# A change to a kernel

A Trainium2 kernel in Tile for eight cores. Each change is traced through the code before it is run; then its result is given, and at the end why.

## The inputs

From the reference program:

~~~python
kernel_name = 'mk_decoder_postln_d1_seqx_r8_faa8b7'
~~~

The reference program's inputs, by name, type and shape, before any split over the cores:

~~~text
x: bfloat16 [8, 256, 128]
ctx_1024: bfloat16 [8, 256, 128]
L0_attn_ln_w: bfloat16 [128]
L0_attn_ln_b: bfloat16 [128]
L0_attn_W_in: bfloat16 [128, 580]
L0_attn_dt_bias: bfloat16 [4]
L0_attn_A_log: bfloat16 [4]
L0_attn_D: bfloat16 [4]
L0_attn_rms_w: bfloat16 [256]
L0_attn_W_out: bfloat16 [256, 128]
L0_xattn_Wq: bfloat16 [128, 128]
L0_xattn_bq: bfloat16 [128]
L0_xattn_Wk: bfloat16 [128, 128]
L0_xattn_bk: bfloat16 [128]
L0_xattn_Wv: bfloat16 [128, 128]
L0_xattn_bv: bfloat16 [128]
L0_xattn_Wo: bfloat16 [128, 128]
L0_xattn_bo: bfloat16 [128]
L0_ffn_gate_kernel: bfloat16 [128, 8]
L0_ffn_w0: bfloat16 [8, 128, 512]
L0_ffn_w1: bfloat16 [8, 128, 512]
L0_ffn_wo: bfloat16 [8, 512, 128]
~~~

## The kernel

This version passes the check below.

~~~python
import numpy as np
import ml_dtypes
from concourse import bass, mybir
F32 = mybir.dt.float32
BF16 = mybir.dt.bfloat16
AF = mybir.ActivationFunctionType
ALU = mybir.AluOpType
PSUM = bass.MemoryType.PSUM
def input_shard_spec():
    return {
        "x": (("core_a", "core_b", "hbm"), None, None),
        "ctx_1024": (("core_a", "core_b", "hbm"), None, None),
    }
C_ID, C_SL, C_U, C_NG, C_HM, C_HB, C_TB, C_TC, C_END = 0, 128, 256, 384, 512, 516, 532, 788, 1044
def _consts():
    c = np.zeros((128, C_END), np.float32)
    i = np.arange(128)
    c[:, C_ID:C_ID + 128] = np.eye(128)
    c[:, C_SL:C_SL + 128] = i[:, None] > i[None, :]
    c[:, C_U:C_U + 128] = i[:, None] <= i[None, :]
    c[:, C_NG:C_NG + 128] = -30000.0 * (i[:, None] > i[None, :])
    t = np.arange(256, dtype=np.float32)
    inv = (1.0 / 10000.0 ** (np.arange(0, 16, 2, dtype=np.float32) / 16.0)).astype(np.float32)
    ang = t[None, :] * inv[:, None]
    cos = np.ones((32, 256), np.float32)
    sin = np.zeros((32, 256), np.float32)
    cos[0:16:2] = np.cos(ang)
    cos[1:16:2] = np.cos(ang)
    sin[0:16:2] = -np.sin(ang)
    sin[1:16:2] = np.sin(ang)
    c[:, C_TB:C_TB + 256] = 0.5 * np.concatenate([cos, sin, cos, sin], 0)
    c[:, C_TC:C_TC + 256] = 0.5 * np.concatenate([cos, cos, sin, sin], 0)
    for j in range(4):
        c[:, C_HM + j] = ((i // 8) % 4) == j
    c[:, C_HB:C_HB + 16] = (i[:, None] // 8) == np.arange(16)[None, :]
    return c.astype(ml_dtypes.bfloat16)
def kernel(tc, ins, outs):
    nc = tc.nc
    V, S, G, T, SP = nc.vector, nc.scalar, nc.gpsimd, nc.tensor, nc.sync
    out = outs[0]
    ctab = nc.inline_tensor(_consts(), name="ktab")
    with tc.sbuf_pool(name="sb", bufs=1) as sb:
        def st(shape, dt, name):
            return sb.tile(shape, dt, name=name)
        _ms = tc.manual_schedule()
        _ms.__enter__()
        x_sb = st([128, 2, 128], BF16, "x_sb")
        cst = st([128, C_END], BF16, "cst")
        WX = st([128, 580], BF16, "WX")
        lnw = st([128, 1], BF16, "lnw")
        lnb = st([128, 1], BF16, "lnb")
        brow = st([128, 260], BF16, "brow")
        e0 = st([128, 128], BF16, "e0")
        alog = st([128, 4], BF16, "alog")
        dsk = st([128, 4], BF16, "dsk")
        ctx = st([128, 2, 128], BF16, "ctx")
        wr = st([128, 4, 128], BF16, "wr")
        bq = st([128, 1], BF16, "bq")
        bk = st([128, 1], BF16, "bk")
        boc = st([128, 1], BF16, "boc")
        rmsw = st([128, 2], BF16, "rmsw")
        wout = st([128, 2, 128], BF16, "wout")
        gate = st([128, 8], BF16, "gate")
        w0 = st([128, 8, 512], BF16, "w0")
        w1 = st([128, 8, 512], BF16, "w1")
        wo = st([128, 8, 4, 128], BF16, "wo")
        def col(v):
            return v[:].rearrange("(p a) -> p a", a=1)
        def row(v):
            return v[:].rearrange("(a p) -> a p", a=1)
        V.memset(brow[:], 0.0)
        SP.dma_start(out=x_sb[:], in_=ins["x"][0].rearrange("(t p) d -> p t d", p=128))
        S.dma_start(out=WX[:], in_=ins["L0_attn_W_in"][:, :])
        SP.dma_start(out=cst[:, 0:C_TB], in_=ctab[:, 0:C_TB])
        S.dma_start(out=alog[:], in_=ins["L0_attn_A_log"][:].partition_broadcast(128))
        SP.dma_start(out=lnw[:], in_=col(ins["L0_attn_ln_w"]))
        S.dma_start(out=lnb[:], in_=col(ins["L0_attn_ln_b"]))
        SP.dma_start(out=brow[0:1, 0:4], in_=row(ins["L0_attn_dt_bias"]))
        SP.dma_start(out=cst[:, C_TB:], in_=ctab[:, C_TB:])
        SP.dma_start(out=dsk[:], in_=ins["L0_attn_D"][:].partition_broadcast(128))
        SP.dma_start(out=ctx[:], in_=ins["ctx_1024"][0].rearrange("(t p) d -> p t d", p=128))
        for i, nm in enumerate(("Wk", "Wv", "Wq", "Wo")):
            SP.dma_start(out=wr[:, i, :], in_=ins["L0_xattn_" + nm][:, :])
        SP.dma_start(out=wout[:], in_=ins["L0_attn_W_out"][:, :].rearrange("(c p) d -> p c d", p=128))
        SP.dma_start(out=rmsw[:], in_=ins["L0_attn_rms_w"][:].rearrange("(c p) -> p c", p=128))
        SP.dma_start(out=bk[:], in_=col(ins["L0_xattn_bk"]))
        SP.dma_start(out=brow[0:1, 4:132], in_=row(ins["L0_xattn_bv"]))
        SP.dma_start(out=bq[:], in_=col(ins["L0_xattn_bq"]))
        SP.dma_start(out=gate[:], in_=ins["L0_ffn_gate_kernel"][:, :])
        SP.dma_start(out=brow[0:1, 132:260], in_=row(ins["L0_xattn_bo"]))
        SP.dma_start(out=boc[:], in_=col(ins["L0_xattn_bo"]))
        for q in range(4):
            e2 = slice(2 * q, 2 * q + 2)
            SP.dma_start(out=w0[:, e2, :], in_=ins["L0_ffn_w0"][e2].rearrange("e d f -> d e f"))
            SP.dma_start(out=w1[:, e2, :], in_=ins["L0_ffn_w1"][e2].rearrange("e d f -> d e f"))
            SP.dma_start(out=wo[:, e2], in_=ins["L0_ffn_wo"][e2].rearrange("e (p c) d -> p e c d", p=128))
        ident = cst[:, C_ID:C_ID + 128]
        SLm = cst[:, C_SL:C_SL + 128]
        Um = cst[:, C_U:C_U + 128]
        NGm = cst[:, C_NG:C_NG + 128]
        ones = st([128, 128], BF16, "ones")
        V.memset(ones[:], 1.0)
        wz = st([128, 512], BF16, "wz")
        V.memset(wz[:], 0.0)
        nhalf = st([128, 2], F32, "nhalf")
        V.memset(nhalf[:], -0.5)
        ebase = st([128, 4], F32, "ebase")
        V.memset(ebase[:], float(np.float32(np.e)))
        V.memset(e0[:], 0.0)
        V.memset(e0[0:1, :], 1.0)
        mean1 = st([128, 128], BF16, "mean1")
        V.memset(mean1[:], 1.0 / 128)
        Vt = st([128, 2, 16, 9], BF16, "Vt")
        V.memset(Vt[:], 1.0)
        warm = st([128, 4], F32, "warm")
        S.activation(out=warm[:, 0:1], in_=nhalf[:, 0:1], func=AF.Softplus)
        def powh(dst, src):
            G.tensor_tensor(out=dst, in0=src, in1=nhalf[:, 0:dst.shape[1]], op=ALU.pow)
        bsts = {}
        def ln_a(src, eps, nm):
            bst = st([128, 6], F32, nm + "_st")
            mv = st([128, 2], F32, nm + "_mv")
            rs = st([128, 1], F32, nm + "_rs")
            V.bn_stats(out=bst[:], in_=src)
            V.bn_aggr(out=mv[:], in_=bst[:])
            V.tensor_scalar(out=rs[:], in0=mv[:, 1:2], scalar1=eps, scalar2=None, op0=ALU.add)
            powh(rs[:], rs[:])
            return mv, rs
        def norm(dst, src, mv, rs):
            V.tensor_scalar(out=dst, in0=src, scalar1=mv[:, 0:1], scalar2=rs[:], op0=ALU.subtract, op1=ALU.mult)
        OT = st([128, 2, 128], BF16, "OT")
        QT = st([128, 2, 128], BF16, "QT")
        Kx = st([128, 4, 256], BF16, "Kx")
        x1b = st([128, 2, 128], BF16, "x1b")
        y1 = st([128, 2, 128], F32, "y1")
        wT = st([128, 4, 128], BF16, "wT")
        Gc = st([128, 8], F32, "Gc")
        Gcb = st([128, 8], BF16, "Gcb")
        WG = st([128, 8], BF16, "WG")
        lgx = st([128, 2, 8], F32, "lgx")
        y1T = st([128, 2, 128], F32, "y1T")
        mv2, rs2 = [None, None], [None, None]
        isq8 = float(1.0 / np.sqrt(np.float32(8.0)))
        with tc.psum_pool(name="pP", bufs=1) as pP, tc.sbuf_pool(name="mw", bufs=4) as mw:
            pools = {}
            pAm = tc.psum_pool(name="pA", bufs=1)
            pools["a"] = pAm.__enter__()
            def ps(bank, shape, dt=F32, name="p"):
                return (pools["a"] if bank in "ABCD" else pP).tile(shape, dt, tag="bank" + bank, name=name)
            hTp = ps("A", [128, 256], BF16, "hTp")
            dtp = ps("B", [128, 2, 4], F32, "dtp")
            bcp = ps("C", [128, 2, 256], F32, "bcp")
            xp = ps("D", [128, 2, 256], F32, "xp")
            zp = ps("E", [128, 2, 256], F32, "zp")
            sg = [None, None, ps("F", [128, 4, 128], F32, "sg2")]
            def pe_warm(bank, n):
                w_ = ps(bank, [128, 512], F32, "wup")
                for _ in range(n):
                    T.matmul(w_[:], lhsT=ones[:], rhs=wz[:], start=True, stop=True)
            pe_warm("H", 8)
            bst = st([128, 2, 6], F32, "l1_st")
            mv1 = st([128, 2, 2], F32, "l1_mv")
            rs1 = st([128, 2], F32, "l1_rs")
            for t in range(2):
                V.bn_stats(out=bst[:, t, :], in_=x_sb[:, t, :])
            for t in range(2):
                V.bn_aggr(out=mv1[:, t, :], in_=bst[:, t, :])
            V.tensor_scalar(out=rs1[:], in0=mv1[:, :, 1], scalar1=1e-6, scalar2=None, op0=ALU.add)
            powh(rs1[:], rs1[:])
            aneg = st([128, 4], F32, "aneg")
            G.tensor_tensor(out=aneg[:], in0=ebase[:], in1=alog[:], op=ALU.pow)
            b_lhs = st([128, 2, 128], BF16, "b_lhs")
            for i in range(2):
                wsl = WX[:, 512 + 32 * i:544 + 32 * i]
                pr = wsl.rearrange("p (a b) -> p a b", b=2)
                if i == 0:
                    dst = b_lhs[:, 0, :].rearrange("p (r s k) -> p s r k", r=2, s=2)
                else:
                    dst = b_lhs[:, 1, :].rearrange("p (s r k) -> p s r k", r=2, s=2)
                V.tensor_copy(out=dst[:, 0], in_=wsl.unsqueeze(1).to_broadcast([128, 2, 32]))
                dsw = dst[:, 1].rearrange("p r (a b) -> p r a b", b=2)
                for b in range(2):
                    V.tensor_copy(out=dsw[:, :, :, b], in_=pr[:, :, 1 - b].unsqueeze(1).to_broadcast([128, 2, 16]))
            x2x = st([128, 2, 128], F32, "x2x")
            S.activation(out=x2x[:], in_=x_sb[:], func=AF.Copy, scale=2.0)
            xn = st([128, 2, 128], BF16, "xn")
            hT = st([128, 256], BF16, "hT")
            for t in range(2):
                V.tensor_scalar(out=xn[:, t, :], in0=x_sb[:, t, :], scalar1=mv1[:, t, 0:1], scalar2=rs1[:, t:t + 1],
                                op0=ALU.subtract, op1=ALU.mult)
                T.transpose(hTp[:, t * 128:(t + 1) * 128], xn[:, t, :], ident)
            V.tensor_scalar(out=hT[:], in0=hTp[:], scalar1=lnw[:], scalar2=lnb[:], op0=ALU.mult, op1=ALU.add)
            sg[0] = ps("A", [128, 4, 128], F32, "sg0")
            for t in range(2):
                T.matmul(dtp[:, t, :], lhsT=hT[:, t * 128:(t + 1) * 128], rhs=WX[:, 576:580], start=True, stop=False)
                T.matmul(dtp[:, t, :], lhsT=e0[:], rhs=brow[:, 0:4], start=False, stop=True)
            for i in range(2):
                T.matmul(bcp[:, i, :], lhsT=b_lhs[:, i, :], rhs=hT[:], start=True, stop=True)
            for t in range(2):
                T.matmul(xp[:, t, :], lhsT=hT[:, t * 128:(t + 1) * 128], rhs=WX[:, 256:512], start=True, stop=True)
            for c in range(2):
                T.matmul(zp[:, c, :], lhsT=WX[:, c * 128:(c + 1) * 128], rhs=hT[:], start=True, stop=True)
            dt = st([128, 2, 4], F32, "dt")
            S.activation(out=dt[:], in_=dtp[:], func=AF.Softplus)
            S.activation(out=warm[:, 1:2], in_=nhalf[:, 0:1], func=AF.Exp)
            sg[1] = ps("B", [128, 4, 128], F32, "sg1")
            ab = st([128, 2, 4], BF16, "ab")
            V.scalar_tensor_tensor(out=ab[:], in0=dt[:], scalar=-1.0, in1=aneg[:].unsqueeze(1).to_broadcast([128, 2, 4]),
                                   op0=ALU.mult, op1=ALU.mult)
            AU = st([128, 2, 4, 128], BF16, "AU")
            for t in range(2):
                V.tensor_tensor(out=AU[:, t], in0=Um.unsqueeze(1).to_broadcast([128, 4, 128]),
                                in1=ab[:, t, :].unsqueeze(2).to_broadcast([128, 4, 128]), op=ALU.mult)
            dth = st([128, 2, 4], F32, "dth")
            V.tensor_scalar(out=dth[:], in0=dt[:], scalar1=0.5, scalar2=None, op0=ALU.mult)
            idD = st([128, 4, 128], BF16, "idD")
            dskf = st([128, 4], F32, "dskf")
            G.tensor_scalar(out=dskf[:], in0=dsk[:], scalar1=0.5, scalar2=None, op0=ALU.mult)
            for h in range(4):
                G.tensor_scalar(out=idD[:, h, :], in0=ident, scalar1=dskf[:, h:h + 1], scalar2=None, op0=ALU.mult)
            woutw = st([128, 2, 128], BF16, "woutw")
            for c in range(2):
                G.tensor_scalar(out=woutw[:, c, :], in0=wout[:, c, :], scalar1=rmsw[:, c:c + 1], scalar2=16.0,
                                op0=ALU.mult, op1=ALU.mult)
            hmf = st([128, 4], F32, "hmf")
            bkm = st([128, 4], F32, "bkm")
            G.tensor_copy(out=hmf[:], in_=cst[:, C_HM:C_HM + 4])
            G.tensor_scalar(out=bkm[:], in0=hmf[:], scalar1=bk[:], scalar2=None, op0=ALU.mult)
            identf = st([128, 128], F32, "identf")
            G.tensor_copy(out=identf[:], in_=ident)
            for i in range(2):
                T.matmul(sg[i][:], lhsT=ident, rhs=NGm.unsqueeze(1).to_broadcast([128, 4, 128]), start=True, stop=False)
                T.matmul(sg[i][:], lhsT=SLm, rhs=AU[:, i], start=False, stop=True)
            tb = st([128, 2, 256], BF16, "tb")
            S.activation(out=tb[:], in_=bcp[:], func=AF.Tanh, scale=0.5)
            PBC = st([128, 2, 256], BF16, "PBC")
            V.scalar_tensor_tensor(out=PBC[:], in0=tb[:], scalar=1.0, in1=bcp[:], op0=ALU.add, op1=ALU.mult)
            V.tensor_tensor(out=PBC[:], in0=PBC[:], in1=cst[:, C_TB:C_TB + 512].rearrange("p (a b) -> p a b", a=2), op=ALU.mult)
            gp = ps("C", [128, 3, 128], F32, "gp")
            T.matmul(gp[:, 0, :], lhsT=PBC[:, 0, 0:128], rhs=PBC[:, 1, 0:128], start=True, stop=True)
            T.matmul(gp[:, 1, :], lhsT=PBC[:, 0, 128:256], rhs=PBC[:, 1, 128:256], start=True, stop=True)
            T.matmul(gp[:, 2, :], lhsT=PBC[:, 0, 0:128], rhs=PBC[:, 1, 128:256], start=True, stop=True)
            T.matmul(sg[2][:], lhsT=SLm, rhs=ab[:, 0, :].unsqueeze(2).to_broadcast([128, 4, 128]), start=True, stop=False)
            T.matmul(sg[2][:], lhsT=ones[:], rhs=AU[:, 1], start=False, stop=True)
            pe_warm("A", 2)
            tx = st([128, 2, 256], BF16, "tx")
            tz = st([128, 2, 256], BF16, "tz")
            sz = st([128, 2, 256], BF16, "sz")
            Px = st([128, 2, 256], BF16, "Px")
            Xc = st([128, 2, 256], BF16, "Xc")
            L = st([128, 3, 4, 128], BF16, "L")
            M = st([128, 3, 4, 128], BF16, "M")
            gs = st([128, 2, 128], BF16, "gs")
            S.activation(out=L[:, 0], in_=sg[0][:], func=AF.Exp)
            S.activation(out=tx[:], in_=xp[:], func=AF.Tanh, scale=0.5)
            S.activation(out=tz[:], in_=zp[:], func=AF.Tanh, scale=0.5)
            S.activation(out=L[:, 1], in_=sg[1][:], func=AF.Exp)
            def mkP(t):
                V.scalar_tensor_tensor(out=Px[:, t], in0=tx[:, t], scalar=1.0, in1=xp[:, t], op0=ALU.add, op1=ALU.mult)
                G.tensor_tensor(out=Xc[:, t].rearrange("p (h d) -> p h d", h=4), in0=Px[:, t].rearrange("p (h d) -> p h d", h=4),
                                in1=dth[:, t, :].unsqueeze(2).to_broadcast([128, 4, 64]), op=ALU.mult)
            def mkM(i):
                g_ = gp[:, 0, :] if i == 0 else gs[:, i - 1, :]
                V.tensor_tensor(out=M[:, i], in0=L[:, i], in1=g_.unsqueeze(1).to_broadcast([128, 4, 128]), op=ALU.mult)
            def mkz(t):
                s_ = slice(t * 128, t * 128 + 128)
                V.scalar_tensor_tensor(out=sz[:, :, s_], in0=tz[:, :, s_], scalar=1.0, in1=zp[:, :, s_], op0=ALU.add, op1=ALU.mult)
            mkP(0)
            mkM(0)
            S.copy(out=gs[:], in_=gp[:, 1:3, :])
            S.activation(out=L[:, 2], in_=sg[2][:], func=AF.Exp)
            mkz(0)
            mkP(1)
            wTp = ps("G", [128, 4, 128], BF16, "wTp")
            for i in range(4):
                T.transpose(wTp[:, i, :], wr[:, i, :], ident)
            S.copy(out=wT[:], in_=wTp[:])
            yz = st([128, 2, 2, 128], BF16, "yz")
            sq = st([128, 2, 2, 128], BF16, "sq")
            x1T = st([128, 2, 128], BF16, "x1T")
            yp, op_, ss_, rr = [None] * 2, [None] * 2, [None] * 2, [None] * 2
            def ystage(lt):
                yp[lt] = ps("AF"[lt], [128, 2, 128], F32, f"yp{lt}")
                for h in range(4):
                    dst = yp[lt][64 * (h % 2):64 * (h % 2) + 64, h // 2, :]
                    hs = slice(h * 64, h * 64 + 64)
                    T.matmul(dst, lhsT=Px[:, lt, hs], rhs=idD[:, h, :], start=True, stop=False)
                    if lt == 0:
                        T.matmul(dst, lhsT=Xc[:, 0, hs], rhs=M[:, 0, h, :], start=False, stop=True)
                    else:
                        T.matmul(dst, lhsT=Xc[:, 1, hs], rhs=M[:, 1, h, :], start=False, stop=False)
                        T.matmul(dst, lhsT=Xc[:, 0, hs], rhs=M[:, 2, h, :], start=False, stop=True)
            def yzstage(lt):
                V.tensor_tensor(out=yz[:, lt], in0=sz[:, :, lt * 128:(lt + 1) * 128], in1=yp[lt][:], op=ALU.mult)
                V.tensor_tensor(out=sq[:, lt], in0=yz[:, lt], in1=yz[:, lt], op=ALU.mult)
                ss_[lt] = ps("CA"[lt], [128, 1], F32, f"ss{lt}")
                op_[lt] = ps("BG"[lt], [128, 128], F32, f"op{lt}")
                for c in range(2):
                    T.matmul(ss_[lt][:], lhsT=sq[:, lt, c, :], rhs=ones[:, 0:1], start=(c == 0), stop=(c == 1))
                for c in range(2):
                    T.matmul(op_[lt][:, 0:128], lhsT=yz[:, lt, c, :], rhs=woutw[:, c, :], start=(c == 0), stop=(c == 1))
            def rms(lt):
                rr[lt] = st([128, 1], F32, f"rr{lt}")
                V.tensor_scalar(out=rr[lt][:], in0=ss_[lt][:], scalar1=4e-6 * 256, scalar2=None, op0=ALU.add)
                powh(rr[lt][:], rr[lt][:])
            def y1stage(lt):
                V.scalar_tensor_tensor(out=y1[:, lt, :], in0=op_[lt][:, 0:128], scalar=rr[lt][:], in1=x2x[:, lt, :],
                                       op0=ALU.mult, op1=ALU.add)
            def ln2(lt):
                mv2[lt], rs2[lt] = ln_a(y1[:, lt, :], 1e-5, f"l2{lt}")
            def x1norm(lt):
                norm(x1b[:, lt, :], y1[:, lt, :], mv2[lt], rs2[lt])
            def x1stage(lt):
                x1Tp = ps("AF"[lt], [128, 128], BF16, f"x1Tp{lt}")
                T.transpose(x1Tp[:], x1b[:, lt, :], ident)
                V.tensor_copy(out=x1T[:, lt], in_=x1Tp[:])
            def qstage(lt):
                qp = ps("BG"[lt], [128, 128], F32, f"qp{lt}")
                T.matmul(qp[:], lhsT=wT[:, 2, :], rhs=x1T[:, lt], start=True, stop=True)
                V.tensor_scalar(out=QT[:, lt], in0=qp[:], scalar1=bq[:], scalar2=None, op0=ALU.add)
            ystage(0)
            cTp = ps("H", [128, 256], BF16, "cTp")
            cT = st([128, 256], BF16, "cT")
            for t in range(2):
                T.transpose(cTp[:, t * 128:(t + 1) * 128], ctx[:, t, :], ident)
            S.copy(out=cT[:], in_=cTp[:])
            yzstage(0)
            mkM(1)
            rms(0)
            mkM(2)
            ystage(1)
            mkz(1)
            kp = ps("C", [128, 256], F32, "kp")
            T.matmul(kp[:], lhsT=wT[:, 0, :], rhs=cT[:], start=True, stop=True)
            vp = ps("D", [128, 2, 128], F32, "vp")
            for t in range(2):
                T.matmul(vp[:, t, :], lhsT=cT[:, t * 128:(t + 1) * 128], rhs=wT[:, 1, :], start=True, stop=False)
                T.matmul(vp[:, t, :], lhsT=e0[:], rhs=brow[:, 4:132], start=False, stop=True)
            for j in range(4):
                S.activation(out=Kx[:, j, :], in_=kp[:], func=AF.Identity, scale=hmf[:, j:j + 1], bias=bkm[:, j:j + 1])
            S.copy(out=Vt[:, :, :, 0:8], in_=vp[:].rearrange("p t (h d) -> p t h d", d=8))
            def router_xa(t):
                y1Tp = ps("H", [128, 128], F32, f"y1Tp{t}")
                T.transpose(y1Tp[:], y1[:, t, :], identf[:])
                V.tensor_copy(out=y1T[:, t, :], in_=y1Tp[:])
            def router_xb(t):
                lgp = ps("H", [128, 8], F32, f"lgp{t}")
                T.matmul(lgp[:], lhsT=y1T[:, t, :], rhs=Gc[:], start=True, stop=True)
                V.tensor_scalar(out=lgx[:, t, :], in0=lgp[:], scalar1=rs2[t][:], scalar2=None, op0=ALU.mult)
            y1stage(0)
            ln2(0)
            gm = ps("H", [128, 32], F32, "gm")
            T.matmul(gm[:, 0:8], lhsT=mean1[:], rhs=gate[:], start=True, stop=True)
            pe_warm("E", 2)
            yzstage(1)
            pe_warm("E", 2)
            x1norm(0)
            rms(1)
            x1stage(0)
            pe_warm("E", 1)
            y1stage(1)
            qstage(0)
            pe_warm("E", 1)
            V.tensor_tensor(out=Gc[:], in0=gate[:], in1=gm[:, 0:8], op=ALU.subtract)
            V.tensor_copy(out=Gcb[:], in_=Gc[:])
            ln2(1)
            pAm.__exit__(None, None, None)
            res = st([128, 2, 128], BF16, "res")
            gcount = [0]
            def pg(shape, dt=F32, name="g"):
                gcount[0] += 1
                return ps("GH"[gcount[0] % 2], shape, dt, name)
            xT = st([128, 2, 128], BF16, "xT")
            xe = st([128, 2, 8, 128], BF16, "xe")
            sps, pts, os_ = {}, {}, {}
            def s_unit(u):
                pS = pools["s"]
                t, jj, gg = u // 4, (u // 2) % 2, u % 2
                sps[u] = pS.tile([128, 2, 512], F32, tag="s", bufs=2, name="sp")
                sv = sps[u][:].rearrange("p g (j k q) -> p g j k q", j=2, k=2)
                for ji in range(2):
                    for kt in range(2):
                        for gi in range(2):
                            g, j = 2 * gg + gi, 2 * jj + ji
                            T.matmul(sv[:, gi, ji, kt, :], lhsT=Kx[32 * g:32 * g + 32, j, kt * 128:(kt + 1) * 128],
                                     rhs=QT[32 * g:32 * g + 32, t, :], start=True, stop=True)
            def e_unit(u):
                pts[u] = mw.tile([128, 2, 2, 2, 128], BF16, tag="pt", name="pt")
                S.activation(out=pts[u][:].rearrange("p g j k q -> p g (j k q)"), in_=sps[u][:], func=AF.Exp, scale=isq8)
            def o_unit(u):
                t, jj, gg = u // 4, (u // 2) % 2, u % 2
                if u == 0:
                    oboth = ps("E", [128, 2, 16, 9], F32, "os")
                    os_[0], os_[1] = oboth[:, 0], oboth[:, 1]
                for gi in range(2):
                    for ji in range(2):
                        h = 4 * (2 * gg + gi) + 2 * jj + ji
                        for kt in range(2):
                            T.matmul(os_[t][:, h, :], lhsT=pts[u][:, gi, ji, kt, :], rhs=Vt[:, kt, h, :],
                                     start=(kt == 0), stop=(kt == 1))
            R = {}
            def r0(t):
                rec = st([128, 16], F32, f"rec{t}")
                on = st([128, 16, 8], BF16, f"on{t}")
                V.reciprocal(out=rec[:], in_=os_[t][:, :, 8])
                V.tensor_tensor(out=on[:], in0=os_[t][:, :, 0:8], in1=rec[:].unsqueeze(2).to_broadcast([128, 16, 8]), op=ALU.mult)
                R[t, "on"] = on
            def r0b(t):
                on = R[t, "on"]
                oTp = pg([128, 128], BF16, "oTp")
                T.transpose(oTp[:], on[:].rearrange("p h d -> p (h d)"), ident)
                V.tensor_copy(out=OT[:, t, :], in_=oTp[:])
            def r1(t):
                ap_ = R[t, "ap"] = pg([128, 136], F32, "ap")
                T.matmul(ap_[:, 0:128], lhsT=ident, rhs=x1b[:, t, :], start=True, stop=False)
                T.matmul(ap_[:, 0:128], lhsT=e0[:], rhs=brow[:, 132:260], start=False, stop=False)
                T.matmul(ap_[:, 0:128], lhsT=OT[:, t, :], rhs=wT[:, 3, :], start=False, stop=True)
                T.matmul(ap_[:, 128:136], lhsT=boc[:].to_broadcast([128, 128]), rhs=Gcb[:], start=True, stop=False)
                T.matmul(ap_[:, 128:136], lhsT=OT[:, t, :], rhs=WG[:], start=False, stop=True)
            def r2(t):
                ap_ = R[t, "ap"]
                R[t, "ln"] = ln_a(ap_[:, 0:128], 1e-5, f"l3{t}")
                lgs = R[t, "lgs"] = st([128, 8], F32, f"lgs{t}")
                V.tensor_tensor(out=lgs[:], in0=lgx[:, t, :], in1=ap_[:, 128:136], op=ALU.add)
                m8 = st([128, 8], F32, f"m8{t}")
                V.max(out=m8[:], in_=lgs[:])
                nb = R[t, "nb"] = st([128, 1], F32, f"nb{t}")
                V.tensor_scalar(out=nb[:], in0=m8[:, 0:1], scalar1=m8[:, 1:2], scalar2=0.5, op0=ALU.add, op1=ALU.mult)
                mk = R[t, "mk"] = st([128, 8], F32, f"mk{t}")
                V.tensor_scalar(out=mk[:], in0=lgs[:], scalar1=m8[:, 1:2], scalar2=0.5, op0=ALU.is_ge, op1=ALU.mult)
            def r3(t):
                mv3, rs3 = R[t, "ln"]
                d8 = R[t, "d8"] = st([128, 8], F32, f"d8{t}")
                V.tensor_scalar(out=d8[:], in0=R[t, "lgs"][:], scalar1=R[t, "nb"][:], scalar2=rs3[:], op0=ALU.subtract, op1=ALU.mult)
                x2b = R[t, "x2b"] = st([128, 128], BF16, f"x2b{t}")
                norm(x2b[:], R[t, "ap"][:, 0:128], mv3, rs3)
                xTp = pg([128, 128], BF16, "xTp")
                T.transpose(xTp[:], x2b[:], ident)
                V.tensor_copy(out=xT[:, t, :], in_=xTp[:])
            def r3t(t):
                tg = R[t, "tg"] = st([128, 8], F32, f"tg{t}")
                S.activation(out=tg[:], in_=R[t, "d8"][:], func=AF.Tanh)
            def r4(t):
                cb = R[t, "cb"] = st([128, 8], BF16, f"cb{t}")
                V.scalar_tensor_tensor(out=cb[:], in0=R[t, "tg"][:], scalar=1.0, in1=R[t, "mk"][:], op0=ALU.add, op1=ALU.mult)
            def r5(t, hf):
                cbp = pg([128, 4, 128], F32, "cbp")
                for e in range(4):
                    T.matmul(cbp[:, e, :], lhsT=R[t, "cb"][:, 4 * hf + e:4 * hf + e + 1].to_broadcast([128, 128]), rhs=ident,
                             start=True, stop=True)
                R[t, "cbp", hf] = cbp
            def r6(t, hf):
                V.tensor_tensor(out=xe[:, t, 4 * hf:4 * hf + 4, :], in0=xT[:, t, :].unsqueeze(1).to_broadcast([128, 4, 128]),
                                in1=R[t, "cbp", hf][:], op=ALU.mult)
            def acc_start(t):
                R[t, "acc"] = ps("FE"[t], [128, 128], F32, f"moe{t}")
                T.matmul(R[t, "acc"][:], lhsT=ident, rhs=R[t, "x2b"][:], start=True, stop=False)
            H = {}
            done = [0, 0]
            OFF = (4, 6, 9, 11, 13)
            def m_h1(u):
                t, e = u // 8, u % 8
                H[u, 1] = pools["h"].tile([128, 512], F32, tag="h", bufs=4, name="h1")
                for c in range(4):
                    T.matmul(H[u, 1][:, c * 128:(c + 1) * 128], lhsT=w0[:, e, c::4], rhs=xT[:, t, :], start=True, stop=True)
            def m_h2(u):
                t, e = u // 8, u % 8
                H[u, 2] = pools["h"].tile([128, 512], F32, tag="h", bufs=4, name="h2")
                for c in range(4):
                    T.matmul(H[u, 2][:, c * 128:(c + 1) * 128], lhsT=w1[:, e, c::4], rhs=xe[:, t, e, :], start=True, stop=True)
            def m_silu(u):
                sl = H[u, "sl"] = mw.tile([128, 512], BF16, tag="sl", name="sl")
                S.activation(out=sl[:], in_=H[u, 1][:], func=AF.Silu)
            def m_mul(u):
                it = H[u, "it"] = mw.tile([128, 512], BF16, tag="it", name="it")
                if u in OFF:
                    h2s = mw.tile([128, 512], BF16, tag="h2s", bufs=2, name="h2s")
                    S.copy(out=h2s[:], in_=H[u, 2][:])
                    G.tensor_tensor(out=it[:], in0=H[u, "sl"][:], in1=h2s[:], op=ALU.mult)
                else:
                    V.tensor_tensor(out=it[:], in0=H[u, "sl"][:], in1=H[u, 2][:], op=ALU.mult)
            def m_wo(u):
                t, e = u // 8, u % 8
                for c in range(4):
                    T.matmul(R[t, "acc"][:], lhsT=H[u, "it"][:, c * 128:(c + 1) * 128], rhs=wo[:, e, c, :],
                             start=False, stop=(done[t] == 7 and c == 3))
                done[t] += 1
            def fin_a(t):
                R[t, "ln4"] = ln_a(R[t, "acc"][:], 1e-5, f"l4{t}")
            def fin_b(t):
                norm(res[:, t, :], R[t, "acc"][:], *R[t, "ln4"])
            pSm = tc.psum_pool(name="pS", bufs=1, reuse_waits="tile")
            pools["s"] = pSm.__enter__()
            s_unit(0)
            s_unit(1)
            e_unit(0)
            T.matmul(gm[:, 8:16], lhsT=wr[:, 3, :], rhs=Gcb[:], start=True, stop=True)
            V.tensor_copy(out=WG[:], in_=gm[:, 8:16])
            router_xa(0)
            x1norm(1)
            x1stage(1)
            router_xb(0)
            qstage(1)
            for u in range(8):
                if u:
                    e_unit(u)
                if u == 4:
                    r0b(0)
                if u == 5:
                    r1(0)
                    r2(0)
                if u + 2 < 8:
                    s_unit(u + 2)
                o_unit(u)
                if u == 0:
                    router_xa(1)
                if u == 1:
                    router_xb(1)
                if u == 3:
                    r0(0)
                if u == 6:
                    r3(0)
                pe_warm("F", 1)
            r3t(0)
            pSm.__exit__(None, None, None)
            pHm = tc.psum_pool(name="pH", bufs=1, reuse_waits="tile")
            pools["h"] = pHm.__enter__()
            S.activation(out=warm[:, 2:3], in_=nhalf[:, 0:1], func=AF.Silu)
            r0(1)
            r4(0)
            m_h1(0)
            m_h1(1)
            r5(0, 0)
            r5(0, 1)
            r6(0, 0)
            r0b(1)
            m_h2(0)
            acc_start(0)
            r6(0, 1)
            r1(1)
            side = {0: lambda: r2(1), 1: lambda: (r3(1), r3t(1)), 2: lambda: (r4(1), r5(1, 0), r5(1, 1)),
                    3: lambda: r6(1, 0), 4: lambda: r6(1, 1), 5: lambda: acc_start(1)}
            pend = []
            for u in range(16):
                if u + 1 < 16:
                    m_h2(u + 1)
                if u + 2 < 16:
                    m_h1(u + 2)
                m_silu(u)
                m_mul(u)
                pend.append((u + (3 if u in OFF else 1), u))
                for due, v in sorted(pend):
                    if due <= u:
                        m_wo(v)
                        pend.remove((due, v))
                        if v // 8 == 0 and done[0] == 8:
                            fin_a(0)
                            side[u + 1] = lambda: fin_b(0)
                if u in side:
                    side[u]()
            for due, v in sorted(pend):
                m_wo(v)
            fin_a(1)
            fin_b(1)
            pHm.__exit__(None, None, None)
        every = [st([128, 8, 128], BF16, f"every{t}") for t in range(2)]
        _ms.__exit__(None, None, None)
        with tc.collective(replica_groups=[list(range(8))], shared_outs=[every[0][:], every[1][:]], sems=2) as cc:
            incs = []
            for t in range(2):
                incs.append(cc.remote_dma_broadcast_einops(every[t][:], res[:, t, :], remote_sem=cc.sems[t],
                                                           repeat="R p d -> S p R d"))
            for t in range(2):
                cc.wait_inc(cc.sems[t], incs[t], acquire=[every[t][:]])
        for t in range(2):
            nc.sync.dma_start(out=out[:, t * 128:(t + 1) * 128, :].rearrange("r p d -> p r d"), in_=every[t][:])
~~~

## The check

Each version is built for the chip and then run in the instruction-level simulator with its race detector on. The run must end, and the outputs must be finite and agree with the reference within bounds. A version can fail by a data race, a semaphore race, a deadlock, NaN or inf, wrong values, a read of memory that it has not written, or a refusal by the build. The simulator fills memory that was never written with NaN and refuses most reads of bytes that still belong to an earlier tile. Tile gives a tile its slot at its first write; tiles of one tag take their slots in the order in which the code first writes them, while other ready work may be reordered; a deadlock over slots is found when the kernel is built.

## Change 1, to the kernel above

~~~diff
--- before.py
+++ after.py
@@ -110,8 +110,12 @@
         V.memset(e0[0:1, :], 1.0)
         mean1 = st([128, 128], BF16, "mean1")
         V.memset(mean1[:], 1.0 / 128)
-        Vt = st([128, 2, 16, 9], BF16, "Vt")
-        V.memset(Vt[:], 1.0)
+        Vx = st([128, 2, 4, 4, 32], BF16, "Vx")
+        Ox = st([128, 4, 32], BF16, "Ox")
+        G.memset(Vx[:], 0.0)
+        G.memset(Ox[:], 0.0)
+        for j in range(4):
+            G.memset(Ox[:, j, 8 * j:8 * j + 8], 1.0)
         warm = st([128, 4], F32, "warm")
         S.activation(out=warm[:, 0:1], in_=nhalf[:, 0:1], func=AF.Softplus)
         def powh(dst, src):
@@ -311,7 +315,7 @@
             def x1norm(lt):
                 norm(x1b[:, lt, :], y1[:, lt, :], mv2[lt], rs2[lt])
             def x1stage(lt):
-                x1Tp = ps("AF"[lt], [128, 128], BF16, f"x1Tp{lt}")
+                x1Tp = ps("AG"[lt], [128, 128], BF16, f"x1Tp{lt}")
                 T.transpose(x1Tp[:], x1b[:, lt, :], ident)
                 V.tensor_copy(out=x1T[:, lt], in_=x1Tp[:])
             def qstage(lt):
@@ -338,7 +342,10 @@
                 T.matmul(vp[:, t, :], lhsT=e0[:], rhs=brow[:, 4:132], start=False, stop=True)
             for j in range(4):
                 S.activation(out=Kx[:, j, :], in_=kp[:], func=AF.Identity, scale=hmf[:, j:j + 1], bias=bkm[:, j:j + 1])
-            S.copy(out=Vt[:, :, :, 0:8], in_=vp[:].rearrange("p t (h d) -> p t h d", d=8))
+            for j in range(4):
+                for t in range(2):
+                    S.copy(out=Vx[:, t, :, j, 8 * j:8 * j + 8],
+                           in_=vp[:, t, :].rearrange("p (g j d) -> p g j d", g=4, j=4)[:, :, j, :])
             def router_xa(t):
                 y1Tp = ps("H", [128, 128], F32, f"y1Tp{t}")
                 T.transpose(y1Tp[:], y1[:, t, :], identf[:])
@@ -353,7 +360,7 @@
             T.matmul(gm[:, 0:8], lhsT=mean1[:], rhs=gate[:], start=True, stop=True)
             pe_warm("E", 2)
             yzstage(1)
-            pe_warm("E", 2)
+            pe_warm("E", 3)
             x1norm(0)
             rms(1)
             x1stage(0)
@@ -374,42 +381,34 @@
             xe = st([128, 2, 8, 128], BF16, "xe")
             sps, pts, os_ = {}, {}, {}
             def s_unit(u):
-                pS = pools["s"]
-                t, jj, gg = u // 4, (u // 2) % 2, u % 2
-                sps[u] = pS.tile([128, 2, 512], F32, tag="s", bufs=2, name="sp")
-                sv = sps[u][:].rearrange("p g (j k q) -> p g j k q", j=2, k=2)
-                for ji in range(2):
-                    for kt in range(2):
-                        for gi in range(2):
-                            g, j = 2 * gg + gi, 2 * jj + ji
-                            T.matmul(sv[:, gi, ji, kt, :], lhsT=Kx[32 * g:32 * g + 32, j, kt * 128:(kt + 1) * 128],
-                                     rhs=QT[32 * g:32 * g + 32, t, :], start=True, stop=True)
+                t, j = u // 4, u % 4
+                sps[u] = pools["s"].tile([128, 4, 2, 128], F32, tag="s", bufs=2, name="sp")
+                for kt in range(2):
+                    for g in (0, 2, 1, 3):
+                        T.matmul(sps[u][:, g, kt, :], lhsT=Kx[32 * g:32 * g + 32, j, kt * 128:(kt + 1) * 128],
+                                 rhs=QT[32 * g:32 * g + 32, t, :], start=True, stop=True)
             def e_unit(u):
-                pts[u] = mw.tile([128, 2, 2, 2, 128], BF16, tag="pt", name="pt")
-                S.activation(out=pts[u][:].rearrange("p g j k q -> p g (j k q)"), in_=sps[u][:], func=AF.Exp, scale=isq8)
+                pts[u] = mw.tile([128, 4, 2, 128], BF16, tag="pt", name="pt")
+                S.activation(out=pts[u][:], in_=sps[u][:], func=AF.Exp, scale=isq8)
+            nd = {}
             def o_unit(u):
-                t, jj, gg = u // 4, (u // 2) % 2, u % 2
+                t, j = u // 4, u % 4
                 if u == 0:
-                    oboth = ps("E", [128, 2, 16, 9], F32, "os")
-                    os_[0], os_[1] = oboth[:, 0], oboth[:, 1]
-                for gi in range(2):
-                    for ji in range(2):
-                        h = 4 * (2 * gg + gi) + 2 * jj + ji
-                        for kt in range(2):
-                            T.matmul(os_[t][:, h, :], lhsT=pts[u][:, gi, ji, kt, :], rhs=Vt[:, kt, h, :],
-                                     start=(kt == 0), stop=(kt == 1))
+                    nd["n"] = ps("E", [128, 2, 128], F32, "num")
+                    nd["d"] = ps("F", [128, 2, 128], F32, "den")
+                for kt in range(2):
+                    fl = dict(start=(j == 0 and kt == 0), stop=(j == 3 and kt == 1))
+                    for g in range(4):
+                        T.matmul(nd["n"][32 * g:32 * g + 32, t, :], lhsT=Vx[:, kt, g, j, :], rhs=pts[u][:, g, kt, :],
+                                 tile_position=(0, 32 * g), **fl)
+                    for g in range(4):
+                        T.matmul(nd["d"][32 * g:32 * g + 32, t, :], lhsT=Ox[:, j, :], rhs=pts[u][:, g, kt, :],
+                                 tile_position=(0, 32 * g), **fl)
             R = {}
             def r0(t):
-                rec = st([128, 16], F32, f"rec{t}")
-                on = st([128, 16, 8], BF16, f"on{t}")
-                V.reciprocal(out=rec[:], in_=os_[t][:, :, 8])
-                V.tensor_tensor(out=on[:], in0=os_[t][:, :, 0:8], in1=rec[:].unsqueeze(2).to_broadcast([128, 16, 8]), op=ALU.mult)
-                R[t, "on"] = on
-            def r0b(t):
-                on = R[t, "on"]
-                oTp = pg([128, 128], BF16, "oTp")
-                T.transpose(oTp[:], on[:].rearrange("p h d -> p (h d)"), ident)
-                V.tensor_copy(out=OT[:, t, :], in_=oTp[:])
+                rec = st([128, 128], F32, f"rec{t}")
+                V.reciprocal(out=rec[:], in_=nd["d"][:, t, :])
+                V.tensor_tensor(out=OT[:, t, :], in0=rec[:], in1=nd["n"][:, t, :], op=ALU.mult)
             def r1(t):
                 ap_ = R[t, "ap"] = pg([128, 136], F32, "ap")
                 T.matmul(ap_[:, 0:128], lhsT=ident, rhs=x1b[:, t, :], start=True, stop=False)
@@ -453,7 +452,7 @@
                 V.tensor_tensor(out=xe[:, t, 4 * hf:4 * hf + 4, :], in0=xT[:, t, :].unsqueeze(1).to_broadcast([128, 4, 128]),
                                 in1=R[t, "cbp", hf][:], op=ALU.mult)
             def acc_start(t):
-                R[t, "acc"] = ps("FE"[t], [128, 128], F32, f"moe{t}")
+                R[t, "acc"] = ps("EF"[t], [128, 128], F32, f"moe{t}")
                 T.matmul(R[t, "acc"][:], lhsT=ident, rhs=R[t, "x2b"][:], start=True, stop=False)
             H = {}
             done = [0, 0]
@@ -493,34 +492,30 @@
             pools["s"] = pSm.__enter__()
             s_unit(0)
             s_unit(1)
-            e_unit(0)
             T.matmul(gm[:, 8:16], lhsT=wr[:, 3, :], rhs=Gcb[:], start=True, stop=True)
             V.tensor_copy(out=WG[:], in_=gm[:, 8:16])
             router_xa(0)
-            x1norm(1)
-            x1stage(1)
-            router_xb(0)
-            qstage(1)
             for u in range(8):
-                if u:
-                    e_unit(u)
-                if u == 4:
-                    r0b(0)
+                e_unit(u)
+                if u + 2 < 8:
+                    s_unit(u + 2)
                 if u == 5:
                     r1(0)
                     r2(0)
-                if u + 2 < 8:
-                    s_unit(u + 2)
                 o_unit(u)
                 if u == 0:
+                    x1norm(1)
+                    x1stage(1)
+                if u == 1:
+                    router_xb(0)
+                    qstage(1)
                     router_xa(1)
-                if u == 1:
+                if u == 2:
                     router_xb(1)
                 if u == 3:
                     r0(0)
                 if u == 6:
                     r3(0)
-                pe_warm("F", 1)
             r3t(0)
             pSm.__exit__(None, None, None)
             pHm = tc.psum_pool(name="pH", bufs=1, reuse_waits="tile")
@@ -533,11 +528,10 @@
             r5(0, 0)
             r5(0, 1)
             r6(0, 0)
-            r0b(1)
             m_h2(0)
+            r1(1)
+            r6(0, 1)
             acc_start(0)
-            r6(0, 1)
-            r1(1)
             side = {0: lambda: r2(1), 1: lambda: (r3(1), r3t(1)), 2: lambda: (r4(1), r5(1, 0), r5(1, 1)),
                     3: lambda: r6(1, 0), 4: lambda: r6(1, 1), 5: lambda: acc_start(1)}
             pend = []
~~~

### Trace

1. The diff in order.
 - `Vt` becomes `Vx` [128,2,4,4,32] and `Ox` [128,4,32], BF16, filled by GpSimd memsets.
 - `x1Tp1` moves from tag bankF to bankG.
 - The single `Vt` copy becomes eight ScalarE copies from `vp` into `Vx`.
 - One `pe_warm("E", …)` grows from 2 to 3.
 - `s_unit` now covers four groups g for one j, in a [128,4,2,128] F32 tile, tag "s", bufs=2.
 - `e_unit` gets matching shapes.
 - `o_unit` writes `num` (bankE) and `den` (bankF) at partitions 32g, with `tile_position=(0, 32 * g)`.
 - `r0` writes `OT` directly and `r0b` is gone, so `pg` parity changes.
 - `moe0` and `moe1` swap banks E and F.
 - The unit loop is reordered, its `pe_warm("F", 1)` is removed, and `r1(1)` moves before `acc_start(0)`.

2. Are all bytes of `Vx` and `Ox` written before use? `G.memset(Vx[:], 0.0)` covers everything, and the copies for j=0..3, t=0,1 fill `Vx[:, t, :, j, 8 * j:8 * j + 8]`, shape [128,4,8]. The source `[:, :, j, :]` of "p (g j d)" is also [128,4,8]. `Ox` gets zeros and then ones at 8j..8j+7. The memsets are SBUF writes, legal for GpSimd, and Tile tracks the overlaps. Growth is about 2 KiB against tens of KiB of free space. Closed.

3. Does the arithmetic hold? Head h = 4g+j owns features 8h..8h+7 = 32g+8j+d. For u=0 (t=0, j=0), `Vx[:, kt, g, 0, :]` contributes to rows 32g..32g+7 and adds zero elsewhere. For u=3 (j=3), it contributes to rows 32g+24..32g+31. `Ox` places the exp sum of that head on the same rows. After j=3, `rec * num` is the normalised output in feature order, which is what the removed transpose used to produce. Every `den` row holds a positive sum. `r0` has one PSUM input per VectorE instruction. Values agree.

4. Do the accumulation flags survive? `start=(j == 0 and kt == 0)` clears the bits of one bank and the quadrant that the matmul writes. Each g has its own quadrant, with `num` and `den` in separate banks. The t=1 start at u=4 clears t=0 bits, but the t=0 group stopped at u=3 (j=3, kt=1) and its data remains. The Trainium skill's PSUM page says `first_mm` clears bits and not data. The column tiles of one bank use disjoint partitions, which that page allows at the same time. Nothing fails here.

5. Tags G and H. `gcount` is raised first, so `r1(0)`'s `ap` takes H, `r3(0)`'s `xTp` takes G, `r5(0,0)` H, `r5(0,1)` G, `r1(1)` H, `r3(1)` G, `r5(1,0)` H and `r5(1,1)` G. Before `ap` at u=5, H last held `lgp1`, read at u=2. `ap` of t=0 is last read in `r3(0)` at u=6, before `r5(0,0)`. `r6(0,0)` reads the H `cbp` before `r1(1)` writes H; `r6(0,1)` reads G before `r3(1)`. The new `x1Tp1` in G follows `op1`, which `y1stage(1)` read, and precedes `qp1`. No cycle appears.

6. Tags E and F. `num` follows `wup` in E, after the last `zp` read in `mkz(1)`. `den` follows `yp1` in F, read by `yzstage(1)`. `r0(1)` reads both before `acc_start(0)` takes E and `acc_start(1)` takes F. `x1stage(1)` at u=0 and `qstage(1)` at u=1 come before `s_unit(4)`, which is issued at u=2. `s_unit(u+2)` follows `e_unit(u)`, so two slots suffice. Order is sound.

7. Now `s_unit`, by bank. One tile is 4*2*128*4 = 4096 bytes, two banks; two slots fill four banks. Offset of (g, kt) is g*1024 + kt*512 bytes, so g=0 and g=1 lie in the first bank, g=2 and g=3 in the second. The operands are `Kx[32 * g:32 * g + 32, j, …]` and `QT[32 * g:32 * g + 32, t, :]`: K=32, starting at partitions 0, 32, 64 and 96, so each g is a different row tile. M is 128, so each matmul writes all four quadrants.

8. Could two row tiles write one bank at once? First trip, kt=0: g=0 to bank 0, g=2 to bank 1, g=1 to bank 0, g=3 to bank 1. Then kt=1 begins with g=0 to bank 0, behind g=1. The Trainium skill's TensorE page gives different row tiles starts about 4 ns apart, while 128 columns take over 50 ns at the warm clock. The interleaving (0, 2, 1, 3) therefore leaves g=0 and g=1 overlapping in bank 0 across all quadrants, at different columns. The Trainium skill's PSUM page states that TensorE writes from different row tiles of one tiling mode into one bank and quadrant collide at four or more columns, and that software must synchronise them.

9. Is there an ordering line? Both are writes by `T` to one tile. Tile gives a same-bank pair of TensorE instructions queue order only, and across row tiles that is insufficient. No other engine stands between them. The old layout put `gi` in the tile's outer free dimension of 512 fp32, so its two row tiles had one bank each and `gg` changed with the tile. That separation is lost. The pattern recurs at the middle trip u=4 (t=1, j=0) and the last u=7.

10. Weighing. Values, flags, slots, initialisation and the moved stages all close. The remaining fault is the unordered bank sharing of row tiles g=0/g=1 and g=2/g=3, first met in `s_unit(0)`. It follows from the addresses on every trip, provided the detector models row-tile concurrency. The forecast is a PSUM bank conflict reported as a data race.

Verdict before the run: it fails with a data race (chance of passing: 27 in 100).

### Result

The version failed with a data race.

~~~text
concourse.bass_interp.WorkerRaceCondition: Worker process crashed during simulation: 1 (exit code 1), 2 (exit code 1), 3 (exit code 1), 4 (exit code 1), 5 (exit code 1), 6 (exit code 1), 7 (exit code 1), 8 (exit code 1)
Worker 1 raised bass_rust.PsumBankConflict: PSUM bank conflict (core 0): PE WRITE(sp_439) and the earlier PE WRITE(sp_439) both use PSUM bank 4, partitions 0-31, and nothing orders them: the earlier instruction is PE instruction #162 and engine PE is only synchronized with PE instructions through #158. PSUM collision: two Tensor Engine matmuls from different row tiles (stationary operands at SBUF partitions 0 and 32, tiling mode 32x128) write the same PSUM bank quadrant (partitions 0-127 and 0-127) without ordering. The PE array runs different row tiles of one tiling mode concurrently; on trn2 [cut]
Prior Instruction I-440 :  PE Matmult wait:S[DVE_88]>=49 out=[dt.float32@sp_439_set:[[1024, 128], [1, 128]]] in=[dt.bfloat16@QT_177_set:[[256, 32], [1, 128]], dt.bfloat16@Kx_178_set:[[1024, 32], [1, 128]]] start_tensor_calc=True stop_tensor_calc=True tile_size=(32, 128) tile_position=(0, 0) ldweights=False  layer=timed_kernel
Current Instruction I-442 :  PE Matmult out=[dt.float32@sp_439_set+256:[[1024, 128], [1, 128]]] in=[dt.bfloat16@QT_177_set+8192:[[256, 32], [1, 128]], dt.bfloat16@Kx_178_set+32768:[[1024, 32], [1, 128]]] start_tensor_calc=True stop_tensor_calc=True tile_size=(32, 128) tile_position=(32, 0) ldweights=False  layer=timed_kernel
Prior Instruction Traceback:
File "kernel.py", line 493, in kernel
s_unit(0)
File "kernel.py", line 388, in s_unit
T.matmul(sps[u][:, g, kt, :], lhsT=Kx[32 * g:32 * g + 32, j, kt * 128:(kt + 1) * 128],
~~~

## Trying a fix

Steps 7 to 9 found this fault. I-440 is `s_unit(0)` with g=0, at tile_position (0, 0). I-442 is g=1, at (32, 0) and element 256 of `sp_439`. Both write PSUM bank 4 unordered. Each bank needs only one row tile.

~~~diff
--- before.py
+++ after.py
@@ -382,10 +382,12 @@
             sps, pts, os_ = {}, {}, {}
             def s_unit(u):
-                t, j = u // 4, u % 4
+                t, jj, gg = u // 4, (u // 2) % 2, u % 2
                 sps[u] = pools["s"].tile([128, 4, 2, 128], F32, tag="s", bufs=2, name="sp")
-                for kt in range(2):
-                    for g in (0, 2, 1, 3):
-                        T.matmul(sps[u][:, g, kt, :], lhsT=Kx[32 * g:32 * g + 32, j, kt * 128:(kt + 1) * 128],
-                                 rhs=QT[32 * g:32 * g + 32, t, :], start=True, stop=True)
+                for ji in range(2):
+                    for kt in range(2):
+                        for gi in range(2):
+                            g, j = 2 * gg + gi, 2 * jj + ji
+                            T.matmul(sps[u][:, 2 * gi + ji, kt, :], lhsT=Kx[32 * g:32 * g + 32, j, kt * 128:(kt + 1) * 128],
+                                     rhs=QT[32 * g:32 * g + 32, t, :], start=True, stop=True)
             def e_unit(u):
                 pts[u] = mw.tile([128, 4, 2, 128], BF16, tag="pt", name="pt")
@@ -393,16 +395,20 @@
             nd = {}
             def o_unit(u):
-                t, j = u // 4, u % 4
+                t, jj, gg = u // 4, (u // 2) % 2, u % 2
                 if u == 0:
                     nd["n"] = ps("E", [128, 2, 128], F32, "num")
                     nd["d"] = ps("F", [128, 2, 128], F32, "den")
-                for kt in range(2):
-                    fl = dict(start=(j == 0 and kt == 0), stop=(j == 3 and kt == 1))
-                    for g in range(4):
-                        T.matmul(nd["n"][32 * g:32 * g + 32, t, :], lhsT=Vx[:, kt, g, j, :], rhs=pts[u][:, g, kt, :],
-                                 tile_position=(0, 32 * g), **fl)
-                    for g in range(4):
-                        T.matmul(nd["d"][32 * g:32 * g + 32, t, :], lhsT=Ox[:, j, :], rhs=pts[u][:, g, kt, :],
-                                 tile_position=(0, 32 * g), **fl)
+                for ji in range(2):
+                    j = 2 * jj + ji
+                    for kt in range(2):
+                        fl = dict(start=(j == 0 and kt == 0), stop=(j == 3 and kt == 1))
+                        for gi in range(2):
+                            g = 2 * gg + gi
+                            T.matmul(nd["n"][32 * g:32 * g + 32, t, :], lhsT=Vx[:, kt, g, j, :],
+                                     rhs=pts[u][:, 2 * gi + ji, kt, :], tile_position=(0, 32 * g), **fl)
+                        for gi in range(2):
+                            g = 2 * gg + gi
+                            T.matmul(nd["d"][32 * g:32 * g + 32, t, :], lhsT=Ox[:, j, :],
+                                     rhs=pts[u][:, 2 * gi + ji, kt, :], tile_position=(0, 32 * g), **fl)
             R = {}
             def r0(t):
~~~

Index `2 * gi + ji` gives each `gi`, hence each row tile, one 2 KiB bank; a later unit reuses it only after `e_unit` has read it. Two slots still fill four banks. For each t, every quadrant of `num` and `den` starts at j=0, kt=0 and stops at j=3, kt=1, before `r0`. The column-tiled writes of `o_unit` were not reached in the first run, so a hidden refusal there is the main risk. Chance of passing: 83 in 100.

The patched version passed the check.

The pass confirms that one row tile per bank within a unit closes the conflict, and that the regrouped `o_unit`, unreached in the first run, also passes the check. The patched version was not run on a chip. The patch cures the fault. It gives up the grouping of four g for one j in each unit, and keeps `Vx`, `Ox`, the column-tiled sums and the absence of the transpose. The cause's "Each bank needs only one row tile" is one cure; a wait between two row tiles would be another.

## Why change 1 failed

The rule that decides the case is in the PSUM page cited in step 8: different row tiles of one tiling mode may not write one bank and quadrant without ordering, and queue order on TensorE does not supply it. Before the change, `gi` chose the bank inside a tile, and a slot was written again only after `e_unit` had read it.

The fault would show on a chip too: that page measured error 1004 at four or more columns, and these matmuls write 128.

The trace in hindsight. The forecast before the run was right. Step 8 decided it, from step 7's bank offsets. Step 5's tag orders recount correctly, and so does step 6's "`s_unit(4)`, which is issued at u=2". The result settles the doubt left in step 10 about whether the detector models row tiles. Steps 2 to 6 concern code that the patched version keeps, apart from `o_unit`, whose matmuls now take two g and two j per unit: for t=0, groups 0 and 1 stop at u=2, and groups 2 and 3 at u=3, still before `r0(0)`.

To carry over. When a change regroups matmuls whose operands take fewer than 128 partitions and start at different ones, compute the PSUM bank of each output and check that no two row tiles of one tiling mode write one bank and quadrant without a wait or an explicit drain between them; alternating the issue order is neither.
